# A change to a kernel

A Trainium2 kernel in raw Bass. Each change is traced through the code before it is run; then its result is given, and at the end why.

## The inputs

From the reference program:

~~~python
kernel_name = 'mk_recurrent_d1_jaxref_r8_1667d9'
~~~

The reference program's inputs, by name, type and shape:

~~~text
L0_attn_hidden_states: float32 [2, 1024, 256]
L0_attn_in_proj_w: float32 [1344, 256]
L0_attn_conv_w: float32 [768, 4]
L0_attn_conv_b: float32 [768]
L0_attn_dt_bias: float32 [64]
L0_attn_A_log: float32 [64]
L0_attn_D: float32 [64]
L0_attn_norm_w: float32 [512]
L0_attn_out_proj_w: float32 [256, 512]
L0_ffn_router_w: float32 [256, 8]
L0_ffn_gate_w: float32 [8, 256, 512]
L0_ffn_up_w: float32 [8, 256, 512]
L0_ffn_down_w: float32 [8, 512, 256]
~~~

## The kernel

This version passes the check below. Parts that the changes do not touch are left out, as marked.

~~~python
from contextlib import ExitStack
import concourse.bass as bass
import numpy as np
from concourse import mybir
FP32 = mybir.dt.float32
I32 = mybir.dt.int32
U32 = mybir.dt.uint32
ALU = mybir.AluOpType
ACT = mybir.ActivationFunctionType
AX = mybir.AxisListType
P = 128
BATCH, SEQ, DM = 2, 1024, 256
DIN, HEADS, HD, NST, KC = 512, 64, 8, 128, 4
EXPERTS, DFF = 8, 512
EPS = 1e-5
TOK = BATCH * SEQ
TILES = TOK // P
TB = SEQ // P
GT = 4
GROUPS = TILES // GT
GW = GT * P
QB = TB // GT
DK = DM // P
HB = DIN // P
XB = HB + 2
LEVELS = 7
PAIRS = LEVELS // 2
SUF = PAIRS
XSLOTS = SUF + 1
HALF = P // 2
DIAG, NEAR = PAIRS * P, (PAIRS + 1) * P
RW_X = P + DIN + HEADS
X_AT, DT_AT = P, P + DIN
WIDE = 3
KF = DFF // P
NT = TILES + EXPERTS - 1
WE = DK * DFF * 2 + KF * DM
RW = HEADS + EXPERTS
XW = DM + 2
FXN = 4
WSLOTS = 2
FIN = 3
LAST = FIN * GT
RING_A, RING_D = 3, 5
Y_RING = 3
FY_RING = 3
C_SUM, C_ONE, C_TRI = 0, XSLOTS, XSLOTS + 1
C_MASK = C_TRI + 1
C_ID = C_MASK + PAIRS
C_NEAR = C_ID + 1
C_REACH = C_NEAR + 1
C_BEFORE = C_REACH + 5
N_CONST = C_BEFORE + 2
V_BIAS, V_ALOG, V_D = 0, HEADS, 2 * HEADS
LOG1P_DEGREE = 8
FACTORS = LOG1P_DEGREE // 2
def times(lev, bit):
    return [t for t in range(P) if (t >> lev) & 1 == bit]
def sources_of(lev):
    low = times(lev, 0)
    return low if lev < WIDE else sorted(low, key=lambda t: (t % (1 << lev), t))
def levels_of(j):
    return 2 * j + 1, 2 * j + 2
def constant_matrices():
    k, t = np.arange(P)[:, None], np.arange(P)[None, :]
    within, masks, reach = [], [], []
    for j in range(PAIRS):
        low, high = levels_of(j)
        lev = np.repeat([low, high], HALF)
        source = np.array(sources_of(low) + sources_of(high))
        target = np.array(times(low, 1) + times(high, 1))
        within.append((k >> lev == source >> lev) & (k > source))
        masks.append((lev[:, None] == lev) & (source[:, None] >> lev + 1 == target >> lev + 1))
    within.append(k > t)
    masks += [k == t, k + 1 == 2 * (t % HALF) + 1]
    for lev in [*range(1, LEVELS), LEVELS, 0, 0]:
# ... lines 77 to 80 left out
    return np.stack([m.astype(np.float32) for m in mats], axis=1)
def log1p_factors():
    cheb = np.polynomial.chebyshev.Chebyshev.interpolate(
        lambda u: np.log1p(u) / u, LOG1P_DEGREE, domain=[0, 1])
    lead = cheb.convert(kind=np.polynomial.Polynomial, domain=[0, 1], window=[0, 1]).coef[-1]
    roots = [r for r in cheb.roots() if r.imag > 0]
    assert len(roots) == FACTORS and lead > 0
    return [(s ** 0.5, -s ** 0.5 * r.real, s * r.imag ** 2)
            for r, s in zip(roots, [lead] + [1.0] * (FACTORS - 1))]
BLOCKS = HB + XB
CUT = [0, 2, 5, 8]
CHUNKS = {"rank": (2, 0), "conv": (0, 1), "flush": (0, 0), "pair": (3, 0), "head": (1, 1), "norm": (0, 0),
          "mask": (0, 0), "mid": (0, PAIRS + 2), "turn": (1, 0), "tail": (1, 0),
          "tx": (1, 0), "gu": (0, 2), "dn": (1, 0), "fy": (0, 0),
          "sum": (0, 0), "rn": (0, 0), "bring": (0, 0), "scale": (0, 0), "load": (0, 0), "fin": (0, 0), "last": (0, 0)}
ORDER = [HB + HB, HB + HB + 1, *range(HB, 2 * HB), *range(HB)]
AHEAD = 4
SQ_BY_PE = [TILES - 3, TILES - 2]
UNITS = [0, 1, 2, 2, 1, 2, 2, 1, 2, 2, 2, 2, 2, 2, 2]
SCALE_ORDER = [0, 2, 1]
FIN_PARTS = [("DVE", 0, 0, GT), ("DVE", 1, 0, GT), ("DVE", 2, 0, GT)]
TAIL_STEPS = {("sum", LAST - 2): [("bring", 0, 0)],
# ... lines 103 to 115 left out
RN_TILES = [(0, LAST), (LAST, LAST + 2), (LAST + 2, LAST + 3), (LAST + 3, LAST + 4)]
def expert_unit(k):
    steps = []
    if k > 1:
        steps.append(("fy", k - 2, 0))
    if k < NT:
        steps.append(("gu", k, 0))
    if k + 1 < NT:
        steps.append(("tx", k + 1, 0))
    if 0 < k <= NT:
        steps.append(("dn", k - 1, 0))
    return steps
def tile_steps(t):
# ... lines 129 to 137 left out
    steps = []
    pair = [("pair", t + 1, 0)] * (u % 2) * ahead
    if ahead:
        steps += [("head", t + 1, 0)] * (t + 2 < TILES) + [("mask", 0, 0)] * (t == 0)
# ... lines 142 to 150 left out
    if ahead:
        steps += [("mask", t + 1, 0), ("turn", t + 1, 0)]
# ... lines 153 to 161 left out
    steps = first[:6] + [("rank", 0, 0)] + first[6:9] + [("head", 0, 0), ("pair", 0, 0)] + first[9:] + [
        ("flush", 0, ORDER[-1]), ("turn", 0, 0)]
# ... lines 164 to 167 left out
    for kind, t, i in steps:
# ... lines 169 to 172 left out
def mixer_moe_kernel(nc, x_in, w_main, w_dr, conv_c, head_v, norm_c, w_out, w_gate, w_up, w_down,
                     consts, out):
    STEPS, AT, A_END, D_END = schedule()
    FIRST = STEPS.index(("head", 0, 0, *AT["head", 0, 0]))
    A_P1 = 3 * GROUPS
    FACTOR = [tuple(float(v) for v in f) for f in log1p_factors()]
    x_dram = x_in.rearrange("(t p) d -> p t d", p=P)
    xs_dram = nc.dram_tensor("x_by_expert", [NT * P, XW], FP32).ap()
    xr_dram = nc.dram_tensor("source_rows", [TILES, P, RW_X], FP32).ap()
    g_dram = nc.dram_tensor("gate_rows", [TOK + FY_RING, DM], FP32).ap()
    o_dram = nc.dram_tensor("mixer_rows", [TOK, DM], FP32).ap()
# ... lines 184 to 187 left out
    with ExitStack() as ctx:
        def sb(name, cols, dt=FP32):
            return ctx.enter_context(nc.sbuf_tensor(name, [P, cols], dt))
        def sem(name):
            return ctx.enter_context(nc.semaphore(name))
        CONST = sb("CONST", N_CONST * P)[:, :].rearrange("p (m t) -> p m t", m=N_CONST)
        W_MAIN = sb("W_MAIN", DK * 2 * (DIN + P))[:, :].rearrange("p (k n) -> p k n", k=DK)
        W_DR = sb("W_DR", DK * RW)[:, :].rearrange("p (k n) -> p k n", k=DK)
        CONVC = sb("CONVC", XB * 5)[:, :].rearrange("p (b j) -> p b j", j=5)
        HEADV = sb("HEADV", 3 * HEADS)
        DPART = sb("DPART", 1)
        NORMC = sb("NORMC", HB)
        W_OUT = sb("W_OUT", HB * DM)[:, :].rearrange("p (b n) -> p b n", b=HB)
        DT = sb("DT", TILES * HEADS)
        DA = sb("DA", TILES * HEADS)
        PROB = sb("PROB", TILES)
        POS = sb("POS", TILES, U32)
        EXPERT_OF = sb("EXPERT_OF", NT + 1, I32)
        MHALF = sb("MHALF", TILES)
        VARS = sb("VARS", TILES)
        RNORM = sb("RNORM", TILES)
        EPSB = sb("EPSB", 1)
        EA = sb("EA", HEADS)
        ZERO = sb("ZERO", XW)[:, :]
        ARENA_COLS = 44160
        ARENA = sb("ARENA", ARENA_COLS)
        place = [0]
        def part(cols):
            at = place[0]
            place[0] += cols
            assert place[0] <= ARENA_COLS, place[0]
            return ARENA[:, at:at + cols]
        XNT_FLAT = part(DK * TOK)
        XNT = XNT_FLAT.rearrange("p (k t) -> p k t", k=DK)
        HIST = part(XB * (KC - 1)).rearrange("p (b j) -> p b j", b=XB)
        CARRY = part(XB * (KC - 1)).rearrange("p (b j) -> p b j", b=XB)
        CTERM = part(XB * (KC - 1)).rearrange("p (b j) -> p b j", b=XB)
        XBC, GATE = [], []
        conv_at = place[0]
        for _ in range(2):
# ... lines 228 to 231 left out
        WEXP = part(WSLOTS * WE).rearrange("p (e c) -> p e c", e=WSLOTS)
        FX = [part(XW) for _ in range(FXN)]
        FXT = [part(DM).rearrange("p (k t) -> p k t", k=DK) for _ in range(2)]
        FT = part(DFF)
        FH = [part(DFF) for _ in range(2)]
        TZ, OC = part(DM), part(DM)
        FY = [part(DM) for _ in range(FY_RING)]
        TOKENS = part(NT).bitcast(U32)
        PB = part(NT)
        rows_at = place[0]
        XS_FLAT = [part(XSLOTS * RW_X + HEADS) for _ in range(2)]
        XS = [flat[:, 0:XSLOTS * RW_X].rearrange("p (l c) -> p l c", l=XSLOTS) for flat in XS_FLAT]
        DT2 = [flat[:, SUF * RW_X + DT_AT:] for flat in XS_FLAT]
        E = [part(XSLOTS * P).rearrange("p (l c h) -> p l c h", l=XSLOTS, c=2) for _ in range(2)]
        ETOT = [part(P).rearrange("p (c h) -> p c h", c=2) for _ in range(2)]
        E2 = [part(XSLOTS * HEADS).rearrange("p (l h) -> p l h", l=XSLOTS) for _ in range(2)]
        GM = [part((PAIRS + 1) * P + HALF) for _ in range(2)]
        SQS = part(P)
        W1 = [part(HALF) for _ in range(2)]
        YN = part(HB * HALF).rearrange("p (b t) -> p b t", b=HB)
        ET = [part((LEVELS + 2) * 64) for _ in range(4)]
        ETS = [part(P) for _ in range(2)]
        DAR = [part(2 * HEADS) for _ in range(2)]
        Y = [part(DIN).rearrange("p (b t) -> p b t", b=HB) for _ in range(Y_RING)]
        SQ = part(DIN).rearrange("p (b t) -> p b t", b=HB)
        S = part(DIN)
        S1 = part(DIN)
        BT = [part(P) for _ in range(2)]
        O_FLAT = part(GT * DM)
        O = [O_FLAT[:, i * DM:(i + 1) * DM] for i in range(GT)]
        UNUSED = [ZERO, *(O_FLAT[:, n * XW:(n + 1) * XW] for n in range(FY_RING - 1))]
        SPP = part(GT * HEADS)
        SPQ = part(FACTORS * GT * HEADS).rearrange("p (f c) -> p f c", f=FACTORS)
        SPB = part(FACTORS)
        place[0] = conv_end
        X = part(TILES * XW).rearrange("p (t d) -> p t d", d=XW)
        XN = X
        STATS = part(TILES * 6).rearrange("p (t s) -> p t s", t=TILES)
        MV = part(TILES * 2).rearrange("p (t s) -> p t s", t=TILES)
        VE = part(TILES)
        RS = part(TILES)
        DTR = part(TILES * RW)
        TE = TILES * EXPERTS
        SIG, R1, R2 = (part(TE) for _ in range(3))
        HOTX = part(TE + EXPERTS)
        HOT = HOTX[:, 0:TE]
        CNTW = part(P)
        IOTA, IOTAF = part(EXPERTS), part(EXPERTS)
        IOTAT, IOTATF = part(NT * EXPERTS), part(NT * EXPERTS)
        FIRST_OF = part(TILES)
        CNTI, CNTS = part(EXPERTS).bitcast(I32), part(EXPERTS).bitcast(I32)
        CNTF, BASE128 = part(EXPERTS), part(EXPERTS)
        ENDS = [part(EXPERTS), part(EXPERTS)]
        LE = part(NT * EXPERTS)
        EXF = part(NT)
        POSF = part(TILES)
        IOTAK = part(TILES)
        assert place[0] <= rows_at, place[0]
        def rows4(flat, n):
            return flat[:, n * GT * DM:(n + 1) * GT * DM].rearrange("p (t d) -> p t d", d=DM)
        ZX, ZO = ([rows4(flat, n) for n in range(FIN)] for flat in (XNT_FLAT, CONV0_FLAT))
        LX, LG = (rows4(flat, FIN) for flat in (XNT_FLAT, CONV0_FLAT))
        ZG = [rows4(CONV0_FLAT, FIN + 1), rows4(WEXP[:, 0, :], 0), rows4(WEXP[:, 1, :], 0)]
        BANKS = [ctx.enter_context(nc.psum_tensor(f"BANK{i}", [P, 512], FP32)) for i in range(RING_A + RING_D)]
        BA, BD = BANKS[:RING_A], BANKS[RING_A:]
        def sems(names):
            return [sem(n) for n in names.split()]
        a_written, a_moved, d_written, d_moved = sems("a_written a_moved d_written d_moved")
# ... lines 300 to 310 left out
        e2_ready, x_scaled, s1_ready, y0_ready, rows_out, gm_zeroed, masked = sems(
            "e2_ready x_scaled s1_ready y0_ready rows_out gm_zeroed masked")
        w1_ready, yd_made, yn_made = sems("w1_ready yd_made yn_made")
        rows_in = [[sem(f"rows_in{par}_{j}") for j in range(PAIRS)] for par in range(2)]
# ... lines 315 to 317 left out
        fx_loaded = [sem(f"fx_loaded{i}") for i in range(FXN)]
        ft_ready, token_kept, fy_made, rn_ready, z_stored = sems("ft_ready token_kept fy_made rn_ready z_stored")
# ... lines 320 to 326 left out
        SP_OPS = FACTORS + 1
        def ident():
            return CONST[:, C_ID, :]
        def bit(ap, lev, value):
            m = 1 << lev
            return ap.rearrange("p b (q o m) -> p b q o m", o=2, m=m)[:, :, :, value, :]
        OFF = PAIRS
        def bank_of_a(n):
            return BA[n % RING_A]
        def bank_of_d(n):
            return BD[n % RING_D]
        def a_of(kind, t, j=0):
            return AT[kind, t, 0][0] + j + 1
        def d_of(kind, t, j=0):
            return AT[kind, t, 0][1] + j + 1
        def y_of(t):
            return Y[t % Y_RING]
        def scaled_of(t, c):
            return t * (PAIRS + 1) - (t + TB - 1) // TB + c + 1
        def news(t):
            return OFF + (0 < t % TB < TB - 1)
        def keeps(t):
            return t % TB < TB - 1
        def slots_before(t):
            return t * XSLOTS - t // TB
        def conv_of(q, i):
            return AT["conv", q, i][1] + 1
        def before(q, i):
            n = ORDER.index(i)
            return None if n == 0 or (q > 0 and n in CUT) else ORDER[n - 1]
        def nth_acc(q, i):
            return q * XB + ORDER.index(i) + 1
        def nth_tanh(q, i):
            return q * BLOCKS + ORDER.index(i) + 1
        def cols_of(t):
            return slice((t % GT) * P, (t % GT + 1) * P)
        def heads_of(ap, t, n=1):
            return ap[:, t * HEADS:(t + n) * HEADS]
        def load_gate_up(k):
            slot = k % WSLOTS
            e = nc.sync.value_load(EXPERT_OF[0:1, k:k + 1], min_val=0, max_val=EXPERTS - 1)
            for at, w in ((0, w_gate), (DK * DFF, w_up)):
                nc.sync.dma_start(WEXP[:, slot, at:at + DK * DFF].rearrange("p (k n) -> p k n", k=DK).unsqueeze(1),
                                  w[bass.ds(e, 1)].rearrange("e (k p) n -> p e k n", p=P)).then_inc(wgu_in[slot], 16)
        def load_down(k):
            slot = k % WSLOTS
            e = nc.sync.value_load(EXPERT_OF[0:1, k:k + 1], min_val=0, max_val=EXPERTS - 1)
            nc.sync.dma_start(WEXP[:, slot, 2 * DK * DFF:].rearrange("p (k n) -> p k n", k=KF).unsqueeze(1),
                              w_down[bass.ds(e, 1)].rearrange("e (k p) n -> p e k n", p=P)).then_inc(wdn_in[slot], 16)
        def load_rows(k):
            nc.sync.dma_start(FX[k % FXN].unsqueeze(1), xs_tiles[:, k:k + 1, :]).then_inc(fx_loaded[k % FXN], 16)
        @block.sync
        def _(sp):
# ... lines 380 to 397 left out
            for slot, unused in enumerate(UNUSED):
                n = (NT + FY_RING - 1 - slot) // FY_RING
                sp.dma_start(xs_tiles[:, slot::FY_RING, :],
                             unused.unsqueeze(1).to_broadcast([P, n, XW])).then_inc(slots_zeroed, 16)
            def sort_rows(t):
                par = t % 2
                sp.wait_ge(a_moved, a_of("head", t))
                sp.wait_ge(d_moved, d_of("head", t))
                sp.dma_start(xr_dram[t], XS[par][:, SUF, :]).then_inc(rows_out, 16)
                sp.wait_ge(rows_out, 16 * (t + 1))
                for j in range(PAIRS):
                    if t > 1:
                        sp.wait_ge(d_moved, d_of("mid", t - 2, j))
                    for half, lev in enumerate(levels_of(j)):
                        rows = xr_dram[t].rearrange("(q o m) c -> q o m c", o=2, m=1 << lev)[:, 0, :, :]
                        if lev >= WIDE:
                            rows = rows.rearrange("q m c -> m q c")
                        sp.dma_start(XS[par][half * 64:half * 64 + 64, j, :], rows).then_inc(rows_in[par][j], 16)
            def store_fin(g):
                sp.wait_ge(fin_made[g], sum(part[1] == g for part in FIN_PARTS))
                sp.dma_start(out_dram[:, g * GT:(g + 1) * GT, :], ZX[g]).then_inc(z_stored, 16)
            def store_last(lo, hi):
                sp.wait_ge(last_made, hi - LAST)
                sp.dma_start(out_dram[:, lo:hi, :], LX[:, lo - LAST:hi - LAST, :]).then_inc(z_stored, 16)
            def sp_step(kind, t, i, a, d):
                if kind == "head":
# ... lines 424 to 438 left out
                if kind == "gu" and t + WSLOTS < NT:
                    sp.wait_ge(d_written, d_of("gu", t, 1))
                    load_gate_up(t + WSLOTS)
                if kind == "dn":
                    if t + WSLOTS < NT:
                        sp.wait_ge(a_written, a_of("dn", t))
                        load_down(t + WSLOTS)
                    if t + FXN < NT:
                        sp.wait_ge(d_moved, d_of("gu", t, 1))
                        load_rows(t + FXN)
                if kind == "bring" and t <= FIN:
                    if t == 0:
                        sp.wait_ge(d_written, conv_of(GROUPS - 1, ORDER[-1]))
                    rows = x_dram[:, t * GT:(t + 1) * GT, :]
                    sp.dma_start(LX if t == FIN else ZX[t], rows).then_inc(x_back[t], 16)
                if kind == "bring" and t > FIN:
                    g = t - FIN - 1
# ... lines 456 to 477 left out
        def _(pool):
# ... lines 479 to 483 left out
            for par in range(2):
                ins = nc.gpsimd.memset(GM[par][:, 0:DIAG], 0.0)
            ins.then_inc(gm_zeroed, 1)
# ... lines 487 to 504 left out
            for t in range(TILES):
                pool.indirect_dma_start(
                    out=xs_dram, out_offset=bass.IndirectOffsetOnAxis(ap=POS[:, t:t + 1], axis=0),
                    in_=XN[:, t, :], in_offset=None).then_inc(scattered, 16)
            pool.wait_ge(da_ready, 1)
            def sources(t):
                par, first = t % 2, t - t % 2
                if t > 1:
                    pool.wait_ge(x_scaled, slots_before(t - 1))
                def scaled(slot):
                    rows = XS[par][:, slot, X_AT:X_AT + DIN].rearrange("p (a h) -> p a h", a=HD)
                    nc.gpsimd.tensor_tensor(
                        out=rows, in0=E2[par][:, slot, :].unsqueeze(1).to_broadcast([P, HD, HEADS]), in1=rows,
                        op=ALU.mult).then_inc(x_scaled, 1)
                pool.wait_ge(a_moved, a_of("pair", first, 1))
                if keeps(t):
                    nc.gpsimd.tensor_tensor(out=E2[par][:, SUF, :], in0=E[t // 2 % 2][:, SUF, par, :], in1=heads_of(DT, t),
                                            op=ALU.mult).then_inc(e2_ready, 1)
                for j in range(PAIRS):
                    pool.wait_ge(rows_in[par][j], 32 * (t // 2 + 1))
                    nc.gpsimd.tensor_tensor(
                        out=E2[par][:, j, :], in0=E[t // 2 % 2][:, j, par, :], in1=XS[par][:, j, DT_AT:],
                        op=ALU.mult).then_inc(e2_ready, 1)
                    pool.wait_ge(e2_ready, slots_before(t) + keeps(t) + 1 + j)
                    scaled(j)
                    if j == 0 and t == TILES - 1:
# ... lines 531 to 535 left out
            def old_state(t):
                pool.wait_ge(d_moved, d_of("mid", t - 1, news(t - 1)))
                nc.gpsimd.tensor_tensor(
                    out=S1.rearrange("p (a h) -> p a h", a=HD), in0=S.rearrange("p (a h) -> p a h", a=HD),
                    in1=ETOT[t // 2 % 2][:, t % 2, :].unsqueeze(1).to_broadcast([P, HD, HEADS]),
                    op=ALU.mult).then_inc(s1_ready, 1)
# ... lines 542 to 576 left out
            def scatter(k):
                pool.wait_ge(token_kept, k + 1)
                pool.wait_ge(fy_made, k + 1)
                pool.indirect_dma_start(
                    out=g_dram, out_offset=bass.IndirectOffsetOnAxis(ap=TOKENS[:, k:k + 1], axis=0),
                    in_=FY[k % FY_RING], in_offset=None).then_inc(g_scattered[k % FY_RING], 16)
# ... lines 583 to 607 left out
        def _(act):
            def conv_copy(q, i):
                blk, bank = i - HB, bank_of_d(AT["conv", q, i][1])
                act.wait_ge(d_written, conv_of(q, i))
                ins = nc.scalar.activation(XBC[q % 2][:, blk, :], bank[:, :], ACT.Identity,
                                           scale=CONVC[:, blk, KC - 1:KC], bias=CONVC[:, blk, KC:KC + 1])
                if q % QB == 0:
                    ins = nc.scalar.activation(HIST[:, blk, :], bank[:, GW - (KC - 1):GW], ACT.Copy)
                ins.then_inc(acc_made, 1)
            def conv_tanh(q, i):
                blk, bank = i - HB, bank_of_d(AT["conv", q, i][1])
                act.wait_ge(taps_done, nth_acc(q, i))
                nc.scalar.activation(bank[:, :], XBC[q % 2][:, blk, :], ACT.Tanh).then_inc(tanh_done, 1)
# ... lines 621 to 644 left out
            def softplus_squares(g):
                if g > 0:
                    act.wait_ge(sp_chain, (g - 1) * SP_OPS + FACTORS)
                for f in range(FACTORS):
                    ins = nc.scalar.activation(SPQ[:, f, :], heads_of(DA, g * GT, GT), ACT.Square,
                                               scale=FACTOR[f][0], bias=SPB[:, f:f + 1])
                ins.then_inc(spq_made, 1)
            def act_step(kind, t, i, a, d):
# ... lines 653 to 670 left out
                if kind == "pair":
# ... lines 672 to 682 left out
                    def spread(columns, source):
                        for c in range(2):
                            for r in range(2):
                                ins = nc.scalar.activation(ET[(t + c) % 4][r * HEADS:(r + 1) * HEADS, columns],
                                                           source[c * HEADS:(c + 1) * HEADS, :], ACT.Exp)
                        ins.then_inc(a_moved, 1)
                    spread(slice(0, 64), bank[:, P:P + 64])
                    act.wait_ge(a_written, a + 3)
                    spread(slice(64, 64 + DIN), bank_of_a(a + 2)[:, :])
                if kind == "head":
                    if t == 0:
                        act.wait_ge(sp_chain, SP_OPS)
                    if t > 1:
                        act.wait_ge(d_moved, d_of("mid", t - 2, news(t - 2)))
                    nc.scalar.activation(DT2[par].rearrange("p (r h) -> p r h", r=2),
                                         heads_of(DT, t).unsqueeze(1).to_broadcast([P, 2, HEADS]), ACT.Copy)
                    act.wait_ge(a_written, a + 1)
                    nc.scalar.activation(XS[par][:, SUF, X_AT:X_AT + DIN], bank_of_a(a)[:, :], ACT.Copy).then_inc(a_moved, 1)
                if kind == "turn":
                    act.wait_ge(a_written, a + 1)
                    bank = bank_of_a(a)
                    if keeps(t):
                        nc.scalar.activation(BT[par], bank[:, 0:P], ACT.Copy)
                    if t > 1:
                        act.wait_ge(y0_ready, t - 1)
                    nc.scalar.activation(W1[par], bank[:, 2 * P:2 * P + HALF], ACT.Copy)
                    nc.scalar.activation(ETS[par], bank[:, P:2 * P], ACT.Identity,
# ... lines 710 to 736 left out
                if kind == "tx":
                    if t > 1:
                        act.wait_ge(d_written, d_of("gu", t - 2, 1))
                    act.wait_ge(a_written, a + 1)
                    nc.scalar.activation(FXT[par], bank_of_a(a)[:, 0:DM].rearrange("p (k t) -> p k t", k=DK),
                                         ACT.Copy).then_inc(a_moved, 1)
                if kind == "gu":
                    if t > 0:
                        act.wait_ge(d_moved, d_of("gu", t - 1, 1))
                    act.wait_ge(d_written, d + 1)
                    nc.scalar.activation(FT, bank_of_d(d)[:, :], ACT.Tanh, scale=0.5).then_inc(ft_ready, 1)
# ... lines 748 to 766 left out
        def _(pe):
            pe.wait_ge(ident_in, 16 * 2)
            def bank_a(n):
                pe.wait_ge(a_moved, n - RING_A + 1)
                return bank_of_a(n)
            def bank_d(n):
                if n >= RING_D:
                    pe.wait_ge(d_moved, n - RING_D + 1)
                return bank_of_d(n)
            def pe_step(kind, t, i, a, d):
# ... lines 777 to 796 left out
                    def sums(bank, at, stationary, moving, cols):
                        return nc.tensor.matmul(bank[:, at:at + cols], lhsT=stationary, rhs=moving, start=True, stop=True)
# ... lines 799 to 816 left out
                if kind == "turn":
                    bank = bank_a(a)
                    if keeps(t):
                        nc.tensor.transpose(bank[:, 0:P], XBC[q % 2][:, HB, cols_of(t)], ident())
                    pe.wait_ge(a_moved, a_of("head", t))
                    pe.wait_ge(d_moved, d_of("head", t))
                    nc.tensor.matmul(bank[:, P:2 * P + HALF],
                                     lhsT=DT2[par], rhs=GM[par][:, DIAG:], start=True, stop=True).then_inc(a_written, 1)
                if kind == "mid":
                    for j in range(PAIRS):
                        bank = bank_d(d + j)
                        pe.wait_ge(x_scaled, slots_before(t) + 1 + j)
                        pe.wait_ge(masked, 2 * (t * PAIRS + j + 1))
                        for blk in range(HB):
                            at = X_AT + blk * P
                            ins = nc.tensor.matmul(bank[:, blk * P:(blk + 1) * P], lhsT=XS[par][:, j, at:at + P],
                                                   rhs=GM[par][:, j * P:(j + 1) * P], start=True, stop=True)
                        ins.then_inc(d_written, 1)
                    if u > 0:
                        bank = bank_d(d + OFF)
                        pe.wait_ge(d_moved, d_of("mid", t - 1, news(t - 1)))
                        for blk in range(HB):
                            ins = nc.tensor.matmul(bank[:, blk * P:(blk + 1) * P], lhsT=S[:, blk * P:(blk + 1) * P],
                                                   rhs=XBC[q % 2][:, HB + 1, cols_of(t)], start=True, stop=True)
                        ins.then_inc(d_written, 1)
                    if keeps(t):
                        bank = bank_d(d + news(t))
                        pe.wait_ge(x_scaled, slots_before(t) + XSLOTS)
                        pe.wait_ge(a_moved, a_of("turn", t))
                        nc.tensor.matmul(bank[:, :], lhsT=BT[par], rhs=XS[par][:, SUF, X_AT:X_AT + DIN], start=True,
                                         stop=True).then_inc(d_written, 1)
                if kind == "tail":
                    bank = bank_a(a)
                    if t == 0:
                        pe.wait_ge(w_out_scaled, 1)
                    pe.wait_ge(hg_ready, t + 1)
                    for blk in range(HB):
                        nc.tensor.matmul(bank[:, 0:DM], lhsT=y_of(t)[:, blk, :], rhs=W_OUT[:, blk, :],
# ... lines 855 to 918 left out
        def _(dve):
            chain = [0]
            def link(ins):
                chain[0] += 1
                ins.then_inc(dve_chain, 1)
                dve.wait_ge(dve_chain, chain[0])
            def tt(out, a, b, op):
                return nc.vector.tensor_tensor(out=out, in0=a, in1=b, op=op)
# ... lines 927 to 949 left out
            def by_expert(ap):
                return ap.rearrange("p (t e) -> p t e", e=EXPERTS)
            def over_tiles(ap):
                return ap.unsqueeze(1).to_broadcast([P, TILES, EXPERTS])
            def over_experts(ap):
                return ap.unsqueeze(2).to_broadcast([P, TILES, EXPERTS])
            def softplus(g, k):
                dt, u = heads_of(DT, g * GT, GT), heads_of(DA, g * GT, GT)
                if k == 0:
                    dve.wait_ge(spq_made, g + 1)
                else:
                    dve.wait_ge(sp_chain, g * SP_OPS + k)
                if k < FACTORS:
                    ins = nc.vector.scalar_tensor_tensor(out=SPP, in0=SPQ[:, k, :], scalar=FACTOR[k][2],
                                                         in1=u if k == 0 else SPP, op0=ALU.add, op1=ALU.mult)
                else:
                    ins = nc.vector.scalar_tensor_tensor(out=dt, in0=dt, scalar=0.0, in1=SPP, op0=ALU.max, op1=ALU.add)
                ins.then_inc(sp_chain, 1)
            def rates(n):
                dve.wait_ge(sp_chain, (n // 2 + 1) * SP_OPS)
                tt(DAR[n % 2].rearrange("p (c h) -> p c h", c=2), heads_of(DT, 2 * n, 2).rearrange("p (c h) -> p c h", c=2),
                   EA[:, :].unsqueeze(1).to_broadcast([P, 2, HEADS]), ALU.mult).then_inc(da_ready, 1)
            def first_softplus(n):
                if n == 0:
                    dve.wait_ge(ea_ready, 2)
                if n < SP_OPS:
                    softplus(0, n)
                elif n < SP_OPS + 2:
                    rates(n - SP_OPS)
            def taps(q, i, d):
                blk, bank = i - HB, bank_of_d(d)
                acc = XBC[q % 2][:, blk, :]
                n = KC if q % QB else KC - 1
                dve.wait_ge(acc_made, nth_acc(q, i))
                done = (q + 1) // QB * XB * (KC - 2) + q // QB * XB * (KC - 1) + ORDER.index(i) * (n - 1)
                for j in range(KC - 2, -1, -1):
                    off = KC - 1 - j
                    ins = nc.vector.scalar_tensor_tensor(out=acc[:, off:], in0=bank[:, 0:GW - off],
                                                         scalar=CONVC[:, blk, j:j + 1], in1=acc[:, off:],
                                                         op0=ALU.mult, op1=ALU.add)
                    if off < n:
                        ins.then_inc(conv_chain, 1)
                        dve.wait_ge(conv_chain, done + off)
                if q % QB:
                    dve.wait_ge(carry_chain, q // QB * 5 + 5)
                    ins = tt(acc[:, 0:KC - 1], acc[:, 0:KC - 1], CARRY[:, blk, :], ALU.add)
                ins.then_inc(taps_done, 1)
            def conv_silu(q, i):
                bank = bank_of_d(AT["conv", q, i][1])
                dve.wait_ge(tanh_done, nth_tanh(q, i))
                if i < HB:
                    half, other, to = GATE[q % 2][:, i, :], bank[:, :], GATE[q % 2][:, i, :]
                else:
                    half, other, to = bank[:, :], XBC[q % 2][:, i - HB, :], XBC[q % 2][:, i - HB, :]
                nc.vector.scalar_tensor_tensor(out=to, in0=half, scalar=1.0, in1=other,
                                               op0=ALU.add, op1=ALU.mult).then_inc(d_moved, 1)
            def dve_step(kind, t, i, a, d):
                par, q = t % 2, t // GT
                if kind == "conv":
# ... lines 1009 to 1011 left out
                    if prev is not None:
# ... lines 1013 to 1015 left out
                if kind == "head":
                    dve.wait_ge(d_written, d + 1)
                    bank = bank_of_d(d)
                    nc.vector.tensor_copy(XS[par][:, SUF, 0:P], bank[:, 0:P])
                    tt(GM[par][:, DIAG:DIAG + P], bank[:, 0:P], CONST[:, C_ID, :], ALU.mult)
                    tt(GM[par][:, NEAR:], bank[:, 0:P].rearrange("p (q o) -> p q o", o=2)[:, :, 1],
                       CONST[:, C_NEAR, 0:HALF], ALU.mult).then_inc(d_moved, 1)
                if kind == "mask":
                    if t == 0:
                        dve.wait_ge(gm_zeroed, 1)
                    for j in range(PAIRS):
                        dve.wait_ge(rows_in[par][j], 32 * (t // 2 + 1))
                        for half, lev in enumerate(levels_of(j)):
                            rows = slice(half * HALF, (half + 1) * HALF)
                            at = j * P + half * HALF
                            g = XS[par][rows, j, 0:P].rearrange("p (q o m) -> p q o m", o=2, m=1 << lev)[:, :, 1, :]
                            allowed = CONST[rows, C_MASK + j, half * HALF:(half + 1) * HALF]
                            tt(GM[par][rows, at:at + HALF].rearrange("p (q m) -> p q m", m=1 << lev), g,
                               allowed.rearrange("p (q m) -> p q m", m=1 << lev), ALU.mult).then_inc(masked, 1)
                if kind == "mid":
                    dve.wait_ge(a_moved, a_of("turn", t))
                    def scale(c):
                        dve.wait_ge(d_written, d + c + 1)
                        z, at = bank_of_d(d + c)[:, :].rearrange("p (b n) -> p b n", b=HB), HALF + c * P
                        tt(z, z, ET[t % 4][:, at:at + P].unsqueeze(1).to_broadcast([P, HB, P]),
                           ALU.mult).then_inc(p_chain, 1)
                    def add(lev):
                        c, second = (lev - 1) // 2, lev % 2 == 0
# ... lines 1044 to 1055 left out
                    def extra(k):
                        later = t // GT + 1
                        if later < GROUPS:
                            if t % GT == 0:
                                softplus(later, k)
                            if t % 2 == 1 and k == SP_OPS - 1:
                                rates(2 * later + t % GT // 2)
# ... lines 1063 to 1091 left out
                    if keeps(t):
# ... lines 1093 to 1096 left out
                        else:
                            nc.vector.tensor_copy(S, bank_of_d(new)[:, :]).then_inc(d_moved, 1)
                    dve.wait_ge(d_moved, new + 1 - keeps(t))
                    dve.wait_ge(d_moved, conv_of(q, HB - 1))
                    tt(y_of(t), y_of(t), GATE[q % 2][:, :, cols_of(t)], ALU.mult).then_inc(hg_ready, 1)
                if kind == "sum" and t not in SQ_BY_PE:
                    dve.wait_ge(sq_made, t + 1)
                    nc.vector.reduce_sum(SQS, SQ.rearrange("p b t -> p t b"), AX.X).then_inc(sq_summed, 1)
                if kind == "gu":
                    slot = t % FXN
                    dve.wait_ge(ft_ready, t + 1)
                    nc.vector.tensor_copy(PB[:, t:t + 1], FX[slot][:, DM + 1:XW])
                    nc.vector.tensor_copy(TOKENS[:, t:t + 1], FX[slot][:, DM:DM + 1]).then_inc(token_kept, 1)
                    nc.vector.scalar_tensor_tensor(out=FT, in0=FT, scalar=1.0, in1=bank_of_d(d)[:, :],
                                                   op0=ALU.add, op1=ALU.mult).then_inc(d_moved, 1)
                    dve.wait_ge(d_written, d + 2)
                    dve.wait_ge(d_moved, d + 1)
                    if t > 1:
                        dve.wait_ge(a_written, a_of("dn", t - 2))
                    tt(FH[par], bank_of_d(d + 1)[:, :], FT, ALU.mult).then_inc(d_moved, 1)
                if kind == "fy":
                    dve.wait_ge(a_moved, a_of("dn", t))
# ... lines 1119 to 1165 left out
            dve.wait_ge(a_written, rank + 1)
            nc.vector.tensor_copy(CNTW, bank_of_a(rank)[:, 0:1].to_broadcast([P, P])).then_inc(a_moved, 1)
            dve.wait_ge(a_moved, A_P1)
            dve.wait_ge(consts_in, 16 * 7)
            by_head = DTR.rearrange("p (t c) -> p t c", c=RW)[:, :, 0:HEADS]
            tt(DT[:, :].rearrange("p (t h) -> p t h", h=HEADS), by_head,
               HEADV[:, V_BIAS:V_BIAS + HEADS].unsqueeze(1).to_broadcast([P, TILES, HEADS]), ALU.add).then_inc(v_ready, 1)
            dve.wait_ge(a_written, rank + 2)
            counted = bank_of_a(rank + 1)
# ... lines 1175 to 1201 left out
def kernel(**inputs):
    import concourse.bacc as bacc
    from concourse.bass_utils import run_bass_kernel_spmd
    def get(name):
        return np.ascontiguousarray(inputs[name])
    def by_p(a):
        return a.reshape(HEADS, HD, *a.shape[1:]).swapaxes(0, 1).reshape(a.shape)
# ... lines 1209 to 1227 left out
    args = [nc.dram_tensor(f"in_{n}", a.shape, FP32, kind="ExternalInput").ap() for n, a in arrays.items()]
    out = nc.dram_tensor("out_0_dram", [TOK, DM], FP32, kind="ExternalOutput").ap()
# ... lines 1230 to 1233 left out
~~~

## The check

Each version is built for the chip and then run in the instruction-level simulator with its race detector on. The run must end, and the outputs must be finite and agree with the reference within bounds. A version can fail by a data race, a semaphore race, a deadlock, NaN or inf, wrong values, a read of memory that it has not written, or a refusal by the build. The simulator fills memory that was never written with NaN and refuses most reads of bytes that still belong to an earlier tile.

## Change 1, to the kernel above

~~~diff
--- before.py
+++ after.py
@@ -28,9 +28,12 @@
 SUF = PAIRS
 XSLOTS = SUF + 1
 HALF = P // 2
-DIAG, NEAR = PAIRS * P, (PAIRS + 1) * P
-RW_X = P + DIN + HEADS
-X_AT, DT_AT = P, P + DIN
+DIAG, NEAR = 0, P
+X_AT = HALF
+DT_AT = X_AT + DIN
+W_AT = [0, *(DT_AT + HEADS + n * HALF for n in range(LEVELS - 2))]
+SLOT = DT_AT + HEADS + HALF
+RW_X = DT_AT + HEADS + (LEVELS - 2) * HALF
 WIDE = 3
 KF = DFF // P
 NT = TILES + EXPERTS - 1
@@ -68,9 +71,8 @@
         low, high = levels_of(j)
         lev = np.repeat([low, high], HALF)
         source = np.array(sources_of(low) + sources_of(high))
-        target = np.array(times(low, 1) + times(high, 1))
         within.append((k >> lev == source >> lev) & (k > source))
-        masks.append((lev[:, None] == lev) & (source[:, None] >> lev + 1 == target >> lev + 1))
+        masks.append(np.concatenate([k >> n + 1 == np.array(times(n, 1)) >> n + 1 for n in (low, high)], axis=1))
     within.append(k > t)
     masks += [k == t, k + 1 == 2 * (t % HALF) + 1]
     for lev in [*range(1, LEVELS), LEVELS, 0, 0]:
@@ -90,7 +92,7 @@
 BLOCKS = HB + XB
 CUT = [0, 2, 5, 8]
 CHUNKS = {"rank": (2, 0), "conv": (0, 1), "flush": (0, 0), "pair": (3, 0), "head": (1, 1), "norm": (0, 0),
-          "mask": (0, 0), "mid": (0, PAIRS + 2), "turn": (1, 0), "tail": (1, 0),
+          "mid": (0, PAIRS + 2), "turn": (1, 0), "tail": (1, 0),
           "tx": (1, 0), "gu": (0, 2), "dn": (1, 0), "fy": (0, 0),
           "sum": (0, 0), "rn": (0, 0), "bring": (0, 0), "scale": (0, 0), "load": (0, 0), "fin": (0, 0), "last": (0, 0)}
 ORDER = [HB + HB, HB + HB + 1, *range(HB, 2 * HB), *range(HB)]
@@ -138,7 +140,7 @@
     steps = []
     pair = [("pair", t + 1, 0)] * (u % 2) * ahead
     if ahead:
-        steps += [("head", t + 1, 0)] * (t + 2 < TILES) + [("mask", 0, 0)] * (t == 0)
+        steps += [("head", t + 1, 0)] * (t + 2 < TILES)
     if t == 1:
         steps.append(("tx", 0, 0))
     steps += conv[:1] * early + pair + conv[1:-1] * early + [("norm", t - 1, 0)] * (u > 0) + conv[-1:] * early
@@ -149,7 +151,7 @@
         steps.append(("sum", t - 1, 0))
     steps.append(("mid", t, 0))
     if ahead:
-        steps += [("mask", t + 1, 0), ("turn", t + 1, 0)]
+        steps.append(("turn", t + 1, 0))
     steps += conv * (not early)
     for unit in units:
         steps += unit * (unit not in early_units)
@@ -239,13 +241,13 @@
         TOKENS = part(NT).bitcast(U32)
         PB = part(NT)
         rows_at = place[0]
-        XS_FLAT = [part(XSLOTS * RW_X + HEADS) for _ in range(2)]
-        XS = [flat[:, 0:XSLOTS * RW_X].rearrange("p (l c) -> p l c", l=XSLOTS) for flat in XS_FLAT]
-        DT2 = [flat[:, SUF * RW_X + DT_AT:] for flat in XS_FLAT]
+        XS_FLAT = [part(PAIRS * SLOT + RW_X) for _ in range(2)]
+        XS = [flat[:, 0:PAIRS * SLOT].rearrange("p (l c) -> p l c", l=PAIRS) for flat in XS_FLAT]
+        ROWS = [flat[:, PAIRS * SLOT:] for flat in XS_FLAT]
         E = [part(XSLOTS * P).rearrange("p (l c h) -> p l c h", l=XSLOTS, c=2) for _ in range(2)]
         ETOT = [part(P).rearrange("p (c h) -> p c h", c=2) for _ in range(2)]
         E2 = [part(XSLOTS * HEADS).rearrange("p (l h) -> p l h", l=XSLOTS) for _ in range(2)]
-        GM = [part((PAIRS + 1) * P + HALF) for _ in range(2)]
+        GM = [part(P + HALF) for _ in range(2)]
         SQS = part(P)
         W1 = [part(HALF) for _ in range(2)]
         YN = part(HB * HALF).rearrange("p (b t) -> p b t", b=HB)
@@ -308,8 +310,8 @@
             "v_ready routed scattered w_out_scaled taps_halved")
         acc_made, taps_done, tanh_done, carry_chain, conv_chain = sems(
             "acc_made taps_done tanh_done carry_chain conv_chain")
-        e2_ready, x_scaled, s1_ready, y0_ready, rows_out, gm_zeroed, masked = sems(
-            "e2_ready x_scaled s1_ready y0_ready rows_out gm_zeroed masked")
+        e2_ready, x_scaled, s1_ready, y0_ready, rows_out, blank_made = sems(
+            "e2_ready x_scaled s1_ready y0_ready rows_out blank_made")
         w1_ready, yd_made, yn_made = sems("w1_ready yd_made yn_made")
         rows_in = [[sem(f"rows_in{par}_{j}") for j in range(PAIRS)] for par in range(2)]
         hg_ready, sq_made, sq_summed, p_chain, y_chain = sems("hg_ready sq_made sq_summed p_chain y_chain")
@@ -358,6 +360,11 @@
             return q * XB + ORDER.index(i) + 1
         def nth_tanh(q, i):
             return q * BLOCKS + ORDER.index(i) + 1
+        def x_rows(par, slot):
+            rows = ROWS[par] if slot == SUF else XS[par][:, slot, :]
+            return rows[:, X_AT:X_AT + DIN]
+        def weights_of(par, j):
+            return XS[par][:, j, :].rearrange("p (c n) -> p c n", n=HALF)[:, ::SLOT // HALF - 1, :]
         def cols_of(t):
             return slice((t % GT) * P, (t % GT + 1) * P)
         def heads_of(ap, t, n=1):
@@ -403,7 +410,7 @@
                 par = t % 2
                 sp.wait_ge(a_moved, a_of("head", t))
                 sp.wait_ge(d_moved, d_of("head", t))
-                sp.dma_start(xr_dram[t], XS[par][:, SUF, :]).then_inc(rows_out, 16)
+                sp.dma_start(xr_dram[t], ROWS[par]).then_inc(rows_out, 16)
                 sp.wait_ge(rows_out, 16 * (t + 1))
                 for j in range(PAIRS):
                     if t > 1:
@@ -412,7 +419,15 @@
                         rows = xr_dram[t].rearrange("(q o m) c -> q o m c", o=2, m=1 << lev)[:, 0, :, :]
                         if lev >= WIDE:
                             rows = rows.rearrange("q m c -> m q c")
-                        sp.dma_start(XS[par][half * 64:half * 64 + 64, j, :], rows).then_inc(rows_in[par][j], 16)
+                        at, w_to = W_AT[lev - 1], half * (SLOT - HALF)
+                        parts = [(X_AT, X_AT, DIN + HEADS), (at, w_to, HALF)]
+                        if lev == 1:
+                            parts = [(0, 0, DT_AT + HEADS)]
+                        if lev == 2:
+                            parts = [(X_AT, X_AT, DIN + HEADS + HALF)]
+                        for lo, to, n in parts:
+                            sp.dma_start(XS[par][half * HALF:(half + 1) * HALF, j, to:to + n],
+                                         rows[:, :, lo:lo + n]).then_inc(rows_in[par][j], 16)
             def store_fin(g):
                 sp.wait_ge(fin_made[g], sum(part[1] == g for part in FIN_PARTS))
                 sp.dma_start(out_dram[:, g * GT:(g + 1) * GT, :], ZX[g]).then_inc(z_stored, 16)
@@ -444,7 +459,7 @@
                         sp.wait_ge(a_written, a_of("dn", t))
                         load_down(t + WSLOTS)
                     if t + FXN < NT:
-                        sp.wait_ge(d_moved, d_of("gu", t, 1))
+                        sp.wait_ge(token_kept, t + 1)
                         load_rows(t + FXN)
                 if kind == "bring" and t <= FIN:
                     if t == 0:
@@ -482,8 +497,9 @@
                 ins = nc.gpsimd.memset(unused[:, DM + 1:XW], 0.0)
             ins.then_inc(zero_made, 1)
             for par in range(2):
-                ins = nc.gpsimd.memset(GM[par][:, 0:DIAG], 0.0)
-            ins.then_inc(gm_zeroed, 1)
+                nc.gpsimd.memset(XS[par][0:HALF, :, SLOT - HALF:], 0.0)
+                ins = nc.gpsimd.memset(XS[par][HALF:, :, 0:HALF], 0.0)
+            ins.then_inc(blank_made, 1)
             nc.gpsimd.memset(MHALF[:, :], -0.5)
             nc.gpsimd.memset(EPSB[:, :], 4 * EPS)
             for f in range(FACTORS):
@@ -512,7 +528,7 @@
                 if t > 1:
                     pool.wait_ge(x_scaled, slots_before(t - 1))
                 def scaled(slot):
-                    rows = XS[par][:, slot, X_AT:X_AT + DIN].rearrange("p (a h) -> p a h", a=HD)
+                    rows = x_rows(par, slot).rearrange("p (a h) -> p a h", a=HD)
                     nc.gpsimd.tensor_tensor(
                         out=rows, in0=E2[par][:, slot, :].unsqueeze(1).to_broadcast([P, HD, HEADS]), in1=rows,
                         op=ALU.mult).then_inc(x_scaled, 1)
@@ -521,9 +537,9 @@
                     nc.gpsimd.tensor_tensor(out=E2[par][:, SUF, :], in0=E[t // 2 % 2][:, SUF, par, :], in1=heads_of(DT, t),
                                             op=ALU.mult).then_inc(e2_ready, 1)
                 for j in range(PAIRS):
-                    pool.wait_ge(rows_in[par][j], 32 * (t // 2 + 1))
+                    pool.wait_ge(rows_in[par][j], (32 if j == 0 else 64) * (t // 2 + 1))
                     nc.gpsimd.tensor_tensor(
-                        out=E2[par][:, j, :], in0=E[t // 2 % 2][:, j, par, :], in1=XS[par][:, j, DT_AT:],
+                        out=E2[par][:, j, :], in0=E[t // 2 % 2][:, j, par, :], in1=XS[par][:, j, DT_AT:DT_AT + HEADS],
                         op=ALU.mult).then_inc(e2_ready, 1)
                     pool.wait_ge(e2_ready, slots_before(t) + keeps(t) + 1 + j)
                     scaled(j)
@@ -694,10 +710,9 @@
                         act.wait_ge(sp_chain, SP_OPS)
                     if t > 1:
                         act.wait_ge(d_moved, d_of("mid", t - 2, news(t - 2)))
-                    nc.scalar.activation(DT2[par].rearrange("p (r h) -> p r h", r=2),
-                                         heads_of(DT, t).unsqueeze(1).to_broadcast([P, 2, HEADS]), ACT.Copy)
+                    nc.scalar.activation(ROWS[par][:, DT_AT:DT_AT + HEADS], heads_of(DT, t), ACT.Copy)
                     act.wait_ge(a_written, a + 1)
-                    nc.scalar.activation(XS[par][:, SUF, X_AT:X_AT + DIN], bank_of_a(a)[:, :], ACT.Copy).then_inc(a_moved, 1)
+                    nc.scalar.activation(x_rows(par, SUF), bank_of_a(a)[:, :], ACT.Copy).then_inc(a_moved, 1)
                 if kind == "turn":
                     act.wait_ge(a_written, a + 1)
                     bank = bank_of_a(a)
@@ -740,6 +755,9 @@
                     act.wait_ge(a_written, a + 1)
                     nc.scalar.activation(FXT[par], bank_of_a(a)[:, 0:DM].rearrange("p (k t) -> p k t", k=DK),
                                          ACT.Copy).then_inc(a_moved, 1)
+                    act.wait_ge(fx_loaded[t % FXN], 16 * (t // FXN + 1))
+                    nc.scalar.activation(PB[:, t:t + 1], FX[t % FXN][:, DM + 1:XW], ACT.Copy)
+                    nc.scalar.activation(TOKENS[:, t:t + 1], FX[t % FXN][:, DM:DM + 1], ACT.Copy).then_inc(token_kept, 1)
                 if kind == "gu":
                     if t > 0:
                         act.wait_ge(d_moved, d_of("gu", t - 1, 1))
@@ -821,16 +839,17 @@
                     pe.wait_ge(a_moved, a_of("head", t))
                     pe.wait_ge(d_moved, d_of("head", t))
                     nc.tensor.matmul(bank[:, P:2 * P + HALF],
-                                     lhsT=DT2[par], rhs=GM[par][:, DIAG:], start=True, stop=True).then_inc(a_written, 1)
+                                     lhsT=heads_of(DT, t).unsqueeze(1).to_broadcast([P, 2, HEADS]), rhs=GM[par], start=True, stop=True).then_inc(a_written, 1)
                 if kind == "mid":
+                    if t == 0:
+                        pe.wait_ge(blank_made, 1)
                     for j in range(PAIRS):
                         bank = bank_d(d + j)
                         pe.wait_ge(x_scaled, slots_before(t) + 1 + j)
-                        pe.wait_ge(masked, 2 * (t * PAIRS + j + 1))
                         for blk in range(HB):
-                            at = X_AT + blk * P
-                            ins = nc.tensor.matmul(bank[:, blk * P:(blk + 1) * P], lhsT=XS[par][:, j, at:at + P],
-                                                   rhs=GM[par][:, j * P:(j + 1) * P], start=True, stop=True)
+                            ins = nc.tensor.matmul(bank[:, blk * P:(blk + 1) * P],
+                                                   lhsT=x_rows(par, j)[:, blk * P:(blk + 1) * P],
+                                                   rhs=weights_of(par, j), start=True, stop=True)
                         ins.then_inc(d_written, 1)
                     if u > 0:
                         bank = bank_d(d + OFF)
@@ -843,7 +862,7 @@
                         bank = bank_d(d + news(t))
                         pe.wait_ge(x_scaled, slots_before(t) + XSLOTS)
                         pe.wait_ge(a_moved, a_of("turn", t))
-                        nc.tensor.matmul(bank[:, :], lhsT=BT[par], rhs=XS[par][:, SUF, X_AT:X_AT + DIN], start=True,
+                        nc.tensor.matmul(bank[:, :], lhsT=BT[par], rhs=x_rows(par, SUF), start=True,
                                          stop=True).then_inc(d_written, 1)
                 if kind == "tail":
                     bank = bank_a(a)
@@ -1009,29 +1028,23 @@
                     if i >= HB:
                         taps(t, i, d)
                     prev = before(t, i)
-                    if prev is not None:
+                    if prev is not None and (t, i) != (0, ORDER[AHEAD]):
                         conv_silu(t, prev)
                 if kind == "flush":
                     conv_silu(t, i)
                 if kind == "head":
                     dve.wait_ge(d_written, d + 1)
                     bank = bank_of_d(d)
-                    nc.vector.tensor_copy(XS[par][:, SUF, 0:P], bank[:, 0:P])
+                    for n, at in enumerate(W_AT):
+                        lev = n + 1
+                        def by_block(ap):
+                            return ap.rearrange("p (q m) -> p q m", m=1 << lev)
+                        g = bank[:, 0:P].rearrange("p (q o m) -> p q o m", o=2, m=1 << lev)[:, :, 1, :]
+                        allowed = CONST[:, C_MASK + n // 2, n % 2 * HALF:(n % 2 + 1) * HALF]
+                        tt(by_block(ROWS[par][:, at:at + HALF]), g, by_block(allowed), ALU.mult)
                     tt(GM[par][:, DIAG:DIAG + P], bank[:, 0:P], CONST[:, C_ID, :], ALU.mult)
                     tt(GM[par][:, NEAR:], bank[:, 0:P].rearrange("p (q o) -> p q o", o=2)[:, :, 1],
                        CONST[:, C_NEAR, 0:HALF], ALU.mult).then_inc(d_moved, 1)
-                if kind == "mask":
-                    if t == 0:
-                        dve.wait_ge(gm_zeroed, 1)
-                    for j in range(PAIRS):
-                        dve.wait_ge(rows_in[par][j], 32 * (t // 2 + 1))
-                        for half, lev in enumerate(levels_of(j)):
-                            rows = slice(half * HALF, (half + 1) * HALF)
-                            at = j * P + half * HALF
-                            g = XS[par][rows, j, 0:P].rearrange("p (q o m) -> p q o m", o=2, m=1 << lev)[:, :, 1, :]
-                            allowed = CONST[rows, C_MASK + j, half * HALF:(half + 1) * HALF]
-                            tt(GM[par][rows, at:at + HALF].rearrange("p (q m) -> p q m", m=1 << lev), g,
-                               allowed.rearrange("p (q m) -> p q m", m=1 << lev), ALU.mult).then_inc(masked, 1)
                 if kind == "mid":
                     dve.wait_ge(a_moved, a_of("turn", t))
                     def scale(c):
@@ -1103,10 +1116,7 @@
                     dve.wait_ge(sq_made, t + 1)
                     nc.vector.reduce_sum(SQS, SQ.rearrange("p b t -> p t b"), AX.X).then_inc(sq_summed, 1)
                 if kind == "gu":
-                    slot = t % FXN
                     dve.wait_ge(ft_ready, t + 1)
-                    nc.vector.tensor_copy(PB[:, t:t + 1], FX[slot][:, DM + 1:XW])
-                    nc.vector.tensor_copy(TOKENS[:, t:t + 1], FX[slot][:, DM:DM + 1]).then_inc(token_kept, 1)
                     nc.vector.scalar_tensor_tensor(out=FT, in0=FT, scalar=1.0, in1=bank_of_d(d)[:, :],
                                                    op0=ALU.add, op1=ALU.mult).then_inc(d_moved, 1)
                     dve.wait_ge(d_written, d + 2)
@@ -1170,6 +1180,7 @@
             by_head = DTR.rearrange("p (t c) -> p t c", c=RW)[:, :, 0:HEADS]
             tt(DT[:, :].rearrange("p (t h) -> p t h", h=HEADS), by_head,
                HEADV[:, V_BIAS:V_BIAS + HEADS].unsqueeze(1).to_broadcast([P, TILES, HEADS]), ALU.add).then_inc(v_ready, 1)
+            conv_silu(0, ORDER[AHEAD - 1])
             dve.wait_ge(a_written, rank + 2)
             counted = bank_of_a(rank + 1)
             link(nc.vector.tensor_scalar_add(CNTI, counted[:, TE:TE + EXPERTS], float(P - 1)))
~~~

### Trace

1. The diff in order.
- Layout constants: `DIAG, NEAR = 0, P`, `X_AT`, `DT_AT`, `W_AT`, `SLOT`, `RW_X`.
- Mask matrices at `C_MASK` are rebuilt for unsorted rows.
- The `mask` step leaves `CHUNKS` and `tile_steps`.
- `XS` keeps PAIRS slots of `SLOT` columns, `ROWS` is split off, `DT2` is dropped, `GM` shrinks.
- `gm_zeroed` and `masked` become `blank_made`; helpers `x_rows` and `weights_of` appear.
- `sort_rows` stores `ROWS` and loads in parts; `rows_in[par][1..2]` now climbs 64 per tile.
- The load of `FX` rows waits on `token_kept`.
- Pool zeroes blank weight columns and has new `rows_in` counts.
- ACT `head` writes `ROWS`; ACT `tx` writes `PB` and `TOKENS`.
- PE `turn` takes `DT` broadcast; PE `mid` takes `weights_of`.
- DVE `head` makes six weight blocks; `mask` is gone; one `conv_silu` moves to the prologue.

2. Constants. With P=128, HALF=64, DIN=512, HEADS=64: `X_AT`=64, `DT_AT`=576, `W_AT`=[0, 640, 704, 768, 832, 896], `SLOT`=704, `RW_X`=640+320=960. One `ROWS` row holds level 1 weights at 0:64, x at 64:576, dt at 576:640, and levels 2 to 6 at 640:960. That covers 960 columns with no gap, so the store `sp.dma_start(xr_dram[t], ROWS[par])` matches `[TILES, P, RW_X]` and reads no unwritten column.

3. Space. `XS_FLAT` was 4*704+64=2880 and is 3*704+960=3072, so two copies add 384 columns. `GM` was 576 and is 192, so two copies drop 768. The arena total falls. `rows_at` is taken before these parts, so the assert on `rows_at` does not move.

4. Mask matrices. For each n the expression compares k [128,1] with 64 targets, giving [128,64]; two side by side give [128,128], the shape of the other matrices. DVE picks `C_MASK + n // 2`, columns `n % 2 * HALF`. For n=0 that is level 1 (`levels_of(0)` low), for n=3 level 4 (`levels_of(1)` high), for n=5 level 6. The target order from `"p (q o m) -> p q o m"` at o=1 is `times(lev, 1)`, as in the matrix. Rows whose bit is 1 get weights too, but `[:, 0, :, :]` of the gather never takes them. `target` is no longer defined; the partly left out lines of `constant_matrices` cannot be checked for it.

5. Gather parts. Level 1, half 0: source 0:640 to 0:640. Level 2, half 1: source 64:704 to 64:704, where 640:704 holds level 2. Level 3, half 0: x and dt to 64:640, then source 704:768 to 0:64. Level 4, half 1: source 768:832 to 640:704. Level 6: source 896:960 to 640:704. Source orders for x and weights are the same `rows` view, so each weight row stays with its x row.

6. Are all bytes under `weights_of` written? The slot is 11 blocks of 64, and `::SLOT // HALF - 1` steps by 10, giving blocks 0 and 10. Partitions 0:64 get block 0 by DMA and block 10 by memset of `XS[par][0:HALF, :, SLOT - HALF:]`. Partitions 64:128 get block 10 by DMA and block 0 by memset. DMA and memset never touch the same bytes, so the zeros last across all tiles. PE waits `blank_made` at t=0. Covered.

7. Counts of `rows_in`. j=0 issues two DMAs, 32 per tile; j=1 and 2 issue four, 64. Pool waits `(32 if j == 0 else 64) * (t // 2 + 1)`: t=0 gives 32/64, t=2 gives 64/128, t=15 gives 256/512. The next loads of that parity wait for `d_of("mid", t - 2, j)`, so the total cannot be met by a later tile's increments. Only the full total is waited on, as the Trainium skill (DMA: Bandwidth & Descriptors) requires.

8. PE `mid` lost its `masked` wait. Does anything order the DMA-written weights before the matmul? `x_scaled >= slots_before(t) + 1 + j` is raised by Pool's `scaled(j)`, behind Pool's wait on the full `rows_in` count, weight DMAs included. Before reuse, SP waits for DVE to be done with bank j of tile t-2, which followed PE's read. Both directions hold.

9. The removed `mask` block also took DVE's waits on `rows_in`. DVE `head(t)` overwrites `ROWS[par]`, which the store for t-2 reads. Is that write still ordered? For t=2, `head` sits in tile 1's steps, after `mid(0)`. DVE `mid(0)` waits `d_written`, PE waited `x_scaled`, Pool waited `rows_in`, and SP issued those loads after `rows_out >= 16`. The printed placement holds for t up to 14; `head(15)` is placed in left-out lines. The chain replaces the lost wait wherever `head(t)` follows `mid(t-2)`.

10. Does Pool's in-place scaling of `x_rows(par, SUF)` meet the store? Slot SUF counts last (`slots_before(t) + XSLOTS`), after the pairs' `rows_in` waits, which follow `rows_out`. ACT's rewrite waits for `d_of("mid", t - 2, news(t - 2))`.

11. DVE `head` operands: one PSUM input (`bank`), one SBUF constant, SBUF output, all starting at partition 0. The VectorE limit of one PSUM tensor input is met. `d_moved` rises on the final `tt` after all six blocks, and SP waits for it. The consts wait `consts_in, 16 * 7` stands in the prologue.

12. PE `turn`: `lhsT` is `heads_of(DT, t)` repeated twice, 128 stationary columns in the order `DT2` had; `rhs=GM[par]` is 192 wide for `bank[:, P:2 * P + HALF]`. DT ordering goes through `a_moved` of `head(t)`, where ACT itself read the same columns. `DT` is finished before ACT's read, and later `softplus` calls write other groups. The stationary operand has a zero step and three dimensions; partitions come only from dim 0, which is intact. Likewise the moving view [128,2,64] against a [128,128] output has 128 elements on each side. The Trainium skill states no ban on either; acceptance by the builder's shape test stays a small risk.

13. Tokens. ACT `tx` waits `fx_loaded[t % FXN] >= 16 * (t // FXN + 1)`: t=0 gives 16, t=4 gives 32, t=22 gives 96. Copies go fp32 to fp32 and fp32 to uint32, both in SBUF; token numbers near 2048 are exact in fp32. `token_kept` is now raised only by ACT, in order of t, and Pool waits for k+1 as before. SP reloads the slot on `token_kept >= t + 1`: by then ACT has waited for PE's transpose (`a_written, a + 1`) and read columns DM and DM+1. DVE `gu` no longer reads `FX`. All readers of the slot are covered.

14. `TOKENS` and `PB` are now written earlier. They lie past WEXP (6144 columns) and FX (1032) from `conv_end`; the early X family reaches about 6900 columns. No overlap. `PB` is read by ACT itself, in `dn`, after its wait for `token_kept >= t + 1`, so that read is ordered.

15. Moved `conv_silu(0, ORDER[3])`, with block 5. The skipped place is `(0, ORDER[4])`, whose predecessor is ORDER[3], so it runs once and `d_moved` keeps its order, provided the first four conv steps precede the new call and the fifth follows it; the calls in the prologue are left out. Could it deadlock? It needs `tanh_done >= 4`, hence taps of ORDER[3]. PE needs no `d_moved` for banks 0 to 4, and `v_ready` is raised just before the new call. ACT's order around that tanh is left out, so no printed cycle exists.

16. Removal of `mask` shortens nothing else: `CHUNKS` gave it (0,0), so bank numbers in `AT` are unchanged.

17. Weighing. No printed line yields a certain fault. The riskiest new access is PE's read of DMA-written weights through `weights_of`, closed by `pe.wait_ge(x_scaled, slots_before(t) + 1 + j)` behind Pool's full `rows_in` waits. Residual risks are ACT's unseen prologue order and acceptance of the multi-dimensional matmul operands. The forecast is a pass.

Verdict before the run: it passes the check (chance of passing: 77 in 100).

### Result

The version was refused by the build.

~~~text
AssertionError: matmul: the stationary operand (lhsT) lowers to [[1024, 128], [0, 2], [1, 64]], which must be a [K, M] pattern with exactly one free dimension (got 3 dims including the partition dim); slice or rearrange lhsT so its free dims merge (the compiler back end: "RHS AP can only have one free dimension")
  line 1241, in kernel: mixer_moe_kernel(nc, *args, out)
  line 784, in mixer_moe_kernel: @block.tensor
  line 936, in _: pe_step(*s)
  line 841, in pe_step: nc.tensor.matmul(bank[:, P:2 * P + HALF],
~~~

## Trying a fix

Step 12 named this operand and left its acceptance as a small risk. `[[1024, 128], [0, 2], [1, 64]]` is `heads_of(DT, t).unsqueeze(1).to_broadcast([P, 2, HEADS])`: a 1024-column row (TILES * HEADS), then a zero-step pair that cannot merge with 64. A contiguous 128-column `DT2` restores one free dimension.

~~~diff
--- before.py
+++ after.py
@@ -249,4 +249,5 @@
         E2 = [part(XSLOTS * HEADS).rearrange("p (l h) -> p l h", l=XSLOTS) for _ in range(2)]
         GM = [part(P + HALF) for _ in range(2)]
+        DT2 = [part(2 * HEADS) for _ in range(2)]
         SQS = part(P)
         W1 = [part(HALF) for _ in range(2)]
@@ -712,4 +713,6 @@
                         act.wait_ge(d_moved, d_of("mid", t - 2, news(t - 2)))
                     nc.scalar.activation(ROWS[par][:, DT_AT:DT_AT + HEADS], heads_of(DT, t), ACT.Copy)
+                    nc.scalar.activation(DT2[par].rearrange("p (r h) -> p r h", r=2),
+                                         heads_of(DT, t).unsqueeze(1).to_broadcast([P, 2, HEADS]), ACT.Copy)
                     act.wait_ge(a_written, a + 1)
                     nc.scalar.activation(x_rows(par, SUF), bank_of_a(a)[:, :], ACT.Copy).then_inc(a_moved, 1)
@@ -840,5 +843,5 @@
                     pe.wait_ge(d_moved, d_of("head", t))
                     nc.tensor.matmul(bank[:, P:2 * P + HALF],
-                                     lhsT=heads_of(DT, t).unsqueeze(1).to_broadcast([P, 2, HEADS]), rhs=GM[par], start=True, stop=True).then_inc(a_written, 1)
+                                     lhsT=DT2[par], rhs=GM[par], start=True, stop=True).then_inc(a_written, 1)
                 if kind == "mid":
                     if t == 0:
~~~

`DT2[par]` lowers to 128 adjacent columns. ACT fills it before the `head` increment on which PE `turn` waits, and its rewrite follows `turn(t-2)` through ACT's own wait in that step. The two parts add 256 columns against the 384 that change 1 freed net. The build stopped before `mid`, so the moving operand of `weights_of` and the moved `conv_silu` remain untested; a pass is likely but not sure. Chance of passing: 77 in 100.

The patched version failed with a data race.

~~~text
RaceCondition: Serialization hazard (Pool instruction with Q7 core 4 writing SBUF partitions 64-79 then Pool instruction with Q7 core 0 writing SBUF partitions 64-79): the earlier instruction is Pool instruction #13 and engine Pool is only synchronized with Pool instructions through #4 when the current instruction issues; two Q7 cores both reading, or both writing, the same 16 SBUF partitions at the same time can corrupt data and hang the Pool engine (seen on trn2 hardware). Make the Pool engine wait for the earlier instruction's completion before it issues the current one.
Earlier instruction:
I-1153 :  PL Memset out=[dt.float32@ARENA_set+40687:[[44160, 128], [1, 1]]] mode=Const constant=0  update:S[zero_made]++1
Current instruction:
I-1155 :  PL Memset out=[dt.float32@ARENA_set+2851180:[[44160, 64], [704, 3], [1, 64]]] mode=Const constant=0 
~~~

### A second try, on top of the first

The first fault is gone: the build accepts `DT2[par]`. The simulator's race detector now shows a fault that it hid. The earlier memset, which raises `zero_made`, starts at partition 0, so core 4 writes partitions 64-79. The current one is `memset(XS[par][HALF:, :, 0:HALF], 0.0)`: its 64 partitions start at 2851180 // 44160 = 64, its step is `SLOT` = 704 and it writes 3 slots of 64 columns. Cores count from that start, so core 0 writes 64-79 with no Pool wait between. The same slip recurs for the other parity, and towards the `MHALF` memset behind the loop. Starting the memset at partition 0 cures all of these without Pool waits. It also zeroes block 0 of partitions 0:64, which DMAs fill, so SP must wait for `blank_made` before the first loads.

~~~diff
--- before.py
+++ after.py
@@ -413,4 +413,6 @@
                 sp.wait_ge(d_moved, d_of("head", t))
                 sp.dma_start(xr_dram[t], ROWS[par]).then_inc(rows_out, 16)
+                if t == 0:
+                    sp.wait_ge(blank_made, 1)
                 sp.wait_ge(rows_out, 16 * (t + 1))
                 for j in range(PAIRS):
@@ -500,5 +502,5 @@
             for par in range(2):
                 nc.gpsimd.memset(XS[par][0:HALF, :, SLOT - HALF:], 0.0)
-                ins = nc.gpsimd.memset(XS[par][HALF:, :, 0:HALF], 0.0)
+                ins = nc.gpsimd.memset(XS[par][:, :, 0:HALF], 0.0)
             ins.then_inc(blank_made, 1)
             nc.gpsimd.memset(MHALF[:, :], -0.5)
~~~

All four memsets now start at partition 0, so each core keeps its own 16 partitions. The new overlap, block 0 of partitions 0:64, is ordered: SP issues every gather after `blank_made`, raised by the last memset and covering both parities. Pool raises it near the start of its program, so a deadlock is unlikely. The run stopped early, so the `weights_of` matmul, the moved `conv_silu` and the placement of `head(15)` have still to prove themselves. Chance of passing: 77 in 100.

The patched version passed the check.

The pass confirms `DT2[par]` and the zeroing together, in the simulator and not on a chip. The patch cures both faults, giving up 256 of the 384 columns saved; ACT again fills `DT2` in each `head`, beside the dt columns of `ROWS`. As to the last try's "SP must wait": SP likely trails the zeroing already, as `head(0)` needs `spq_made` and ACT's squares read `SPB`, which left-out lines likely fill after it.

## Why change 1 failed

Two rules decide. The build's message gives the first: the `lhsT` of a plain matmul such as this one must lower, once its free dims have merged, to exactly one free dimension, whatever its element count. Before the change the broadcast was only the input of an activation, and PE read the staged, contiguous copy.

The second is that a Pool compute instruction counts its Q7 cores from the start partition of its operand. Two Pool instructions that start at different partitions can thus put different cores on the same 16, and the Trainium skill (GPSIMD Engine Reference) states that consecutive Pool instructions are no barrier between the cores. The old `memset(GM[par][:, 0:DIAG], 0.0)` started at partition 0, as did the `MHALF` memset after it.

On a chip. The build refuses this version, so no program exists and nothing reaches a chip.

The trace in hindsight. Step 12 went wrong. It described the operand exactly ("a zero step and three dimensions"), tested only the partition dimension and the element count, and, knowing of no ban, rated a refusal only "a small risk".

The printed code gave a warning. In the old `DT2` the first copy also served the stored row, but the second served only to lay the same 64 columns out twice for `lhsT`. Other printed operands, such as `lhsT=BT[par]` and `lhsT=y_of(t)[:, blk, :]`, keep one free dimension. Step 12's doubt about the moving view was unfounded: `rhs=weights_of(par, j)` stays in the patched version, which passed.

Step 6 missed the second fault. It asked which bytes the memsets cover and closed with "Covered", without asking which core writes them: `XS[par][HALF:, :, 0:HALF]` starts at partition 64, unlike the memset that raises `zero_made` ahead of it.

Step 14's "about 6900 columns" recounts to 6775, still below 6144 + 1032 = 7176. Step 17's "No printed line yields a certain fault" is false: the `lhsT` line and the memset that starts at partition 64 both do.

To carry over. When a change feeds a matmul's `lhsT` from a new view, such as a broadcast in place of a staged copy, write out its [step, count] pairs and check that the free dimensions merge into one; a zero-step repeat over a run of several columns does not. When a Pool instruction starts at another partition than an earlier one that Pool has not waited for, check which core each gives to the same 16 partitions; where the cores differ and both read or both write there, align the starts or put a wait for the earlier one or an explicit drain on Pool between them.
